# A change to a kernel

A Trainium2 kernel in Tile for eight cores. Each change is traced through the code before it is run; then its result is given, and at the end why.

## The inputs

From the reference program:

~~~python
kernel_name = 'mk_decoder_postln_d1_seqx_r4_7480cc'
~~~

The reference program's inputs, by name, type and shape, before any split over the cores:

~~~text
x: bfloat16 [16, 112, 512]
ctx_2048: bfloat16 [16, 375, 512]
L0_attn_gamma: bfloat16 [512]
L0_attn_beta: bfloat16 [512]
L0_attn_W1: bfloat16 [128, 512]
L0_attn_b1: bfloat16 [128]
L0_attn_W2: bfloat16 [64, 128]
L0_attn_b2: bfloat16 [64]
L0_attn_W3: bfloat16 [1, 64]
L0_attn_b3: bfloat16 [1]
L0_attn_Wqkv: bfloat16 [192, 512]
L0_attn_bqkv: bfloat16 [192]
L0_attn_Wout: bfloat16 [512, 64]
L0_attn_bout: bfloat16 [512]
L0_xattn_Wq: bfloat16 [512, 512]
L0_xattn_bq: bfloat16 [512]
L0_xattn_Wkv: bfloat16 [512, 1024]
L0_xattn_bkv: bfloat16 [1024]
L0_xattn_Wp: bfloat16 [512, 512]
L0_xattn_bp: bfloat16 [512]
L0_ffn_w1: bfloat16 [1408, 512]
L0_ffn_w2: bfloat16 [1408, 512]
L0_ffn_w3: bfloat16 [512, 1408]
~~~

## The kernel

This version passes the check below.

~~~python
import heapq
import math
from itertools import chain
import concourse.bass as bass
import concourse.tile as tile
from concourse import mybir
from concourse.kernels.custom_comms.mesh import (
    tile_mesh_allgather_device,
    tile_mesh_alltoall_device,
)
A = mybir.AluOpType
F = mybir.ActivationFunctionType
X = mybir.AxisListType.X
XY = mybir.AxisListType.XY
BF = mybir.dt.bfloat16
F16 = mybir.dt.float16
F32 = mybir.dt.float32
RG = [list(range(8))]
ALL = ("core_a", "core_b", "hbm")
S = 112
D = 512
NK = 6000
KT = 125
NT = 48
NG = 12
KR = 64
NTOP = 11
BLOCKS = [(0, 1), (1, 1), (2, 1), (3, 2), (5, 2), (7, 2), (9, 1), (10, 1), (11, 1), (12, 1), (13, 1)]
QB = 128
HQ = 896
SENT = -3.0e38
E_SCALE = 32768.0
LN_E = math.log(E_SCALE)
def input_shard_spec():
    return {
        "x": (ALL, None, None),
        "ctx_2048": (ALL, None, None),
        "L0_ffn_w1": (ALL, None),
        "L0_ffn_w2": (ALL, None),
        "L0_ffn_w3": (None, ALL),
    }
def bf16_round(v):
    import numpy as np
    u = np.array([v], np.float32).view(np.uint32)
    u = ((u + 0x7FFF + ((u >> 16) & 1)) >> 16) << 16
    return float(u.astype(np.uint32).view(np.float32)[0])
def kernel(tc, ins, outs):
    from contextlib import ExitStack
    with ExitStack() as st:
        K(tc, ins, outs, st).run()
class K:
    def __init__(self, tc, ins, outs, st):
        self.tc, self.nc, self.ins, self.out = tc, tc.nc, ins, outs[0]
        self.st = st
        pool = lambda name, bufs, **k: st.enter_context(tc.tile_pool(name=name, bufs=bufs, **k))
        self.c = pool("const", 1)
        self.w = pool("work", 2)
        self.sm = pool("small", 4)
        self.ep = pool("e16", 5)
        self.pro = None
    def main_pools(self):
        psum = lambda name, bufs: self.st.enter_context(
            self.tc.tile_pool(name=name, bufs=bufs, space=bass.MemoryType.PSUM, reuse_waits="tile"))
        self.mx = psum("mx", 2)
        self.ex = psum("ex", 3)
        self.small_pool = self.ex
        self.av = psum("av", 1)
        self.acc = self.av.tile([128, 2, 256], F32, name="acc")
    def wide(self, name):
        return self.mx.tile([128, 2, 512], F32, name=name, tag="mx")
    def bank(self, name, dtype=F32, tag="ms"):
        shape = [128, 512 if dtype == F32 else 1024]
        if self.pro is not None:
            return self.pro.tile(shape, dtype, name=name, tag=tag, bufs={"dp": 2, "kv": 2, "si": 1, "ms": 3}[tag])
        if self.small_pool is self.mx:
            t = self.wide(name)[:, 0]
            return t if dtype == F32 else t.bitcast(dtype)
        return self.ex.tile(shape, dtype, name=name, tag="ex")
    def run(self):
        drain = lambda gen: [None for _ in gen]
        self.setup()
        self.loads()
        with self.tc.tile_pool(name="pro", bufs=2, space=bass.MemoryType.PSUM) as self.pro:
            self.prologue()
        self.pro = None
        self.main_pools()
        E = mybir.EngineType
        with self.tc.manual_schedule(engines={E.PE, E.Activation, E.DVE, E.Pool}):
            self.cross()
            self.small_pool = self.ex
            drain(self.tail(1))
    def prologue(self):
        def take(gen, n=1):
            for _ in range(n):
                if next(gen, self) is self:
                    return False
            return True
        wm = self.bank("wm", tag="si")
        for _ in range(14):
            self.nc.tensor.matmul(wm[:], self.zerob[:, 0:128], self.zerob[:], start=True, stop=True)
        self.prep_l0()
        f0, kv = self.l0_front(0), self.kv_front()
        take(f0)
        self.prep_late()
        take(f0, 16)
        back = self.l0_back(0)
        f1, fw = self.l0_front(1), self.ffn_weights()
        take(fw, 2)
        self.prep_blocks()
        more, turn = True, 0
        while more or take(kv):
            for _ in range(3):
                more = take(f0) or take(back)
            take(kv)
            turn += 1
            take(f1, turn == 4)
        take(f1, 6)
        first = chain(f1, self.l0_back(1))
        self.rest = [(0, 1, 19, first), (3, 1, 400, self.v_back()), (27, 1, 400, self.v_sums()),
                     (20, 2, 400, first), (58, 1, 400, self.load_wp()), (70, 4, 400, fw)]
    def warm(self, n, src):
        for _ in range(n):
            self.nc.tensor.matmul(self.acc[:].rearrange("p a q -> p (a q)"), self.zerob[:, 0:128], src, start=True, stop=True)
    def at(self, dt, fn):
        self.seq += 1
        heapq.heappush(self.queue, (self.now + dt, self.seq, fn))
    def cross(self):
        self.queue, self.seq, self.now, self.pend = [], 0, 0, []
        self.warm(4, self.kS[:, 0, 238:750])
        ready = lambda m: (BLOCKS[m][0] + BLOCKS[m][1]) * NG + 9
        m, g, credit, tail, waiting = 0, 0, 0.0, None, []
        while m < len(BLOCKS) or self.queue or self.pend or waiting:
            now = self.now
            while self.queue and self.queue[0][0] <= now:
                heapq.heappop(self.queue)[2]()
            credit = min(credit + (1.12 if now < 117 else 1.25 if now < 14 * NG else 1.0), 2.0)
            steps = 0
            while m < len(BLOCKS) and now >= ready(m) and credit >= 1.0:
                credit -= 1.0
                steps += 1
                self.scores(m, g)
                waiting.append((m, g))
                if steps == 1 and now < 14 * NG:
                    self.max_unit(now // NG, now % NG)
                if self.pend:
                    self.pend.pop(0)()
                m, g = (m, g + 1) if g + 1 < NG * BLOCKS[m][1] else (m + 1, 0)
                if len(waiting) >= 4:
                    self.attend(*waiting.pop(0))
            if not steps:
                if now < 14 * NG:
                    self.max_unit(now // NG, now % NG)
                if self.pend:
                    self.pend.pop(0)()
                if waiting:
                    self.attend(*waiting.pop(0))
            if now == 14 * NG:
                tail = self.tail(0)
            for begin, every, end, gen in self.rest:
                if begin <= now < end and (now - begin) % every == 0:
                    next(gen, None)
            if tail is not None and m < len(BLOCKS):
                next(tail, None)
            self.now += 1
        for _ in tail:
            pass
    def setup(self):
        nc, c = self.nc, self.c
        self.zerob = c.tile([128, 512], BF, name="zerob")
        nc.vector.memset(self.zerob[:], 0.0)
        self.idf = c.tile([128, 128], F32, name="idf")
        nc.gpsimd.memset(self.idf[:], 1.0)
        nc.gpsimd.affine_select(
            out=self.idf[:], in_=self.idf[:], compare_op=A.is_equal, fill=0.0, base=0,
            pattern=[[-1, 128]], channel_multiplier=1,
        )
        self.idb = c.tile([128, 128], BF, name="idb")
        nc.vector.tensor_copy(self.idb[:], self.idf[:])
        self.nidb = c.tile([128, 128], BF, name="nidb")
        nc.vector.tensor_scalar(self.nidb[:], self.idf[:], -1.0, None, A.mult)
        self.offd = c.tile([128, 128], F32, name="offd")
        nc.vector.tensor_scalar(self.offd[:], self.idf[:], -1.0, 1.0, A.mult, A.add)
        self.onef = c.tile([128, 128], F32, name="onef")
        nc.vector.memset(self.onef[:], 1.0)
        self.oneb = c.tile([128, 128], BF, name="oneb")
        nc.vector.memset(self.oneb[:], 1.0)
        self.oneh = c.tile([128, 32], F16, name="oneh")
        nc.vector.memset(self.oneh[:], 1.0)
        self.magic = c.tile([128, 1], F32, name="magic")
        nc.vector.memset(self.magic[:], 1536.0)
        self.mhalf = c.tile([128, 1], F32, name="mhalf")
        nc.vector.memset(self.mhalf[:], -0.5)
    def loads(self):
        nc, c, i = self.nc, self.c, self.ins
        col = lambda ap: ap.unsqueeze(1)
        self.x_sb = c.tile([S, 2, D], BF, name="x_sb")
        nc.sync.dma_start(self.x_sb[:], i["x"].rearrange("b s d -> s b d"))
        self.W1 = c.tile([128, D], BF, name="W1", tag="wm0")
        nc.scalar.dma_start(self.W1[:], i["L0_attn_W1"][:, :])
        self.Wqkv = c.tile([128, 2, D], BF, name="Wqkv", tag="wm3")
        nc.scalar.dma_start(self.Wqkv[:, 0], i["L0_attn_Wqkv"][0:128, :])
        nc.scalar.dma_start(self.Wqkv[0:64, 1], i["L0_attn_Wqkv"][128:192, :])
        small = c.tile([128, 16], BF, name="small_b")
        nc.vector.memset(small[:], 0.0)
        nc.sync.dma_start(small[:, 0:4], i["L0_attn_gamma"].rearrange("(k p) -> p k", p=128))
        nc.sync.dma_start(small[:, 4:8], i["L0_attn_beta"].rearrange("(k p) -> p k", p=128))
        nc.sync.dma_start(small[:, 8:9], col(i["L0_attn_b1"][:]))
        nc.scalar.dma_start(small[0:64, 9:10], col(i["L0_attn_b2"][:]))
        nc.scalar.dma_start(small[64:128, 9:10], col(i["L0_attn_b2"][:]))
        nc.scalar.dma_start(small[:, 12:13], i["L0_attn_b3"][:].unsqueeze(0).broadcast_to([128, 1]))
        nc.scalar.dma_start(small[0:64, 13:14], i["L0_attn_W3"].rearrange("o g -> g o"))
        nc.scalar.dma_start(small[64:128, 13:14], i["L0_attn_W3"].rearrange("o g -> g o"))
        self.smallf = c.tile([128, 16], F32, name="small_f")
        nc.vector.tensor_copy(self.smallf[:, 0:9], small[:, 0:9])
        nc.vector.tensor_copy(self.smallf[:, 9:16], small[:, 9:16])
        self.small = small
        self.W2 = c.tile([64, 128], BF, name="W2")
        nc.sync.dma_start(self.W2[:], i["L0_attn_W2"][:, :])
        rows = c.tile([65, 1024], BF, name="rows")
        nc.sync.dma_start(rows[64:65, 512:704], i["L0_attn_bqkv"][:].unsqueeze(0))
        big = c.tile([128, 8192], BF, name="big", tag="s16")
        self.cx = big[:KT, 0:3072].rearrange("p (t d) -> p t d", t=6)
        ctxr = i["ctx_2048"].rearrange("b s d -> (b s) d").rearrange("(t p) d -> p t d", p=KT)
        self.Wkv = big[:, 3072:7168].rearrange("p (k c) -> p k c", k=4)
        wkv = i["L0_xattn_Wkv"].rearrange("(k p) c -> p k c", p=128)
        nc.sync.dma_start(self.cx[:, 0:3], ctxr[:, 0:3])
        nc.scalar.dma_start(self.Wkv[:, :, 0:512], wkv[:, :, 0:512])
        nc.sync.dma_start(rows[0:1, :], i["L0_xattn_bkv"][:].unsqueeze(0))
        nc.sync.dma_start(self.Wkv[:, :, 512:1024], wkv[:, :, 512:1024])
        nc.sync.dma_start(self.cx[:, 3:6], ctxr[:, 3:6])
        self.Wout = c.tile([128, 4, 64], BF, name="Wout")
        nc.sync.dma_start(self.Wout[:], i["L0_attn_Wout"].rearrange("(k p) c -> p k c", p=128))
        nc.sync.dma_start(rows[64:65, 0:512], i["L0_attn_bout"][:].unsqueeze(0))
        nc.sync.dma_start(rows[32:33, 0:512], i["L0_xattn_bq"][:].unsqueeze(0))
        nc.sync.dma_start(rows[32:33, 512:1024], i["L0_xattn_bp"][:].unsqueeze(0))
        self.brow = {
            "bk": (0, rows[0:1, 0:512]), "bv": (0, rows[0:1, 512:1024]),
            "bq": (32, rows[32:33, 0:512]), "bp": (32, rows[32:33, 512:1024]),
            "bout": (64, rows[64:65, 0:512]), "bqkv": (64, rows[64:65, 512:704]),
        }
        self.Wq = c.tile([128, 4, 512], BF, name="Wq")
        nc.sync.dma_start(self.Wq[:], i["L0_xattn_Wq"].rearrange("(k p) c -> p k c", p=128))
        self.w12 = c.tile([88, 2, 2, D], BF, name="w12", tag="w12")
        nc.sync.dma_start(self.w12[:, 0], i["L0_ffn_w1"].rearrange("(t p) d -> p t d", p=88))
        nc.sync.dma_start(self.w12[:, 1], i["L0_ffn_w2"].rearrange("(t p) d -> p t d", p=88))
        self.w3 = c.tile([128, 4, 176], BF, name="w3")
        nc.sync.dma_start(self.w3[:], i["L0_ffn_w3"].rearrange("(k p) h -> p k h", p=128))
    def bias(self, out, name, rows):
        p, row = self.brow[name]
        self.nc.tensor.matmul(out, self.oneb[p:p + 1, :rows], row, start=False, stop=True)
    def transpose4(self, dst, src, rows, cols=128, n=4, eng=None, tag="ms"):
        nc = self.nc
        p = self.bank("tp", BF, tag)
        pv = p[:].rearrange("p (n r) -> p n r", r=1024 // n)
        for k in range(n):
            nc.tensor.transpose(pv[:cols, k, :rows], src(k), self.idb[:rows, :rows])
        (eng or nc.scalar.copy)(dst, pv[:cols, :, :rows])
    def prep_l0(self):
        nc, c = self.nc, self.c
        self.W1T = c.tile([128, 4, 128], BF, name="W1T")
        self.transpose4(self.W1T[:], lambda k: self.W1[:, k * 128:(k + 1) * 128], 128, tag="dp")
        self.WqkvT = c.tile([128, 4, 192], BF, name="WqkvT")
        self.transpose4(self.WqkvT[:, :, 0:128], lambda k: self.Wqkv[:, 0, k * 128:(k + 1) * 128], 128, tag="kv")
        self.transpose4(self.WqkvT[:, :, 128:192], lambda k: self.Wqkv[0:64, 1, k * 128:(k + 1) * 128], 64, tag="kv")
    def prep_late(self):
        nc, c = self.nc, self.c
        self.W2T = c.tile([128, 64], BF, name="W2T")
        self.transpose4(self.W2T[:].unsqueeze(1), lambda k: self.W2[:], 64, n=1)
        self.WoutT = c.tile([64, 4, 128], BF, name="WoutT")
        self.transpose4(self.WoutT[:], lambda k: self.Wout[:, k, :], 128, cols=64)
        self.Z = c.tile([128, 226], BF, name="Z")
        nc.vector.memset(self.Z[:], 0.0)
        nc.vector.tensor_copy(self.Z[0:64, 111:112], self.small[0:64, 13:14])
        nc.vector.tensor_copy(self.Z[64:128, 113:114], self.small[64:128, 13:14])
        self.iota = c.tile([S, S], F32, name="iota")
        nc.gpsimd.iota(self.iota[:], pattern=[[1, S]], base=0, channel_multiplier=0, allow_small_or_imprecise_dtypes=True)
        self.iotab = c.tile([S, S], BF, name="iotab")
        nc.vector.tensor_copy(self.iotab[:], self.iota[:])
    def prep_blocks(self):
        nc, c = self.nc, self.c
        chi = bf16_round(LN_E)
        clo = bf16_round(LN_E - chi)
        self.mt = []
        for k in range(2):
            m = c.tile([128, 2, 64], BF, name=f"mt{k}")
            nc.gpsimd.memset(m[:], 0.0)
            nc.gpsimd.memset(m[:, :, 34:35], chi)
            nc.gpsimd.memset(m[:, :, 35:36], clo)
            self.mt.append(m)
        self.qT = [c.tile([128, HQ], BF, name=f"qT{h}") for h in range(2)]
        self.oS = [c.tile([64, HQ], BF, name=f"oS{h}") for h in range(2)]
        self.er = {}
        self.x1f = [c.tile([S, D], F32, name=f"x1f{h}") for h in range(2)]
    def ln_stats(self, y, eps=1e-5):
        nc = self.nc
        stt = self.sm.tile([S, 6], F32, name="ln_st")
        mv = self.sm.tile([S, 2], F32, name="ln_mv")
        nc.vector.bn_stats(stt[:], y)
        nc.vector.bn_aggr(mv[:], stt[:])
        ve = self.sm.tile([S, 1], F32, name="ln_ve")
        rs = self.sm.tile([S, 1], F32, name="ln_rs")
        self.tc.keep_in_program_order(nc.gpsimd.tensor_scalar(ve[:], mv[:, 1:2], eps, 1.0, A.add, A.mult))
        nc.gpsimd.tensor_tensor(rs[:], ve[:], self.mhalf[:S], A.pow)
        return mv[:, 0:1], rs[:]
    def ln_hops(self, y, eps=1e-5):
        nc = self.nc
        stt = self.sm.tile([S, 6], F32, name="ln_st")
        mv = self.sm.tile([S, 2], F32, name="ln_mv")
        ve = self.sm.tile([S, 1], F32, name="ln_ve")
        rs = self.sm.tile([S, 1], F32, name="ln_rs")
        nc.vector.bn_stats(stt[:], y)
        yield
        nc.vector.bn_aggr(mv[:], stt[:])
        yield
        nc.gpsimd.tensor_scalar(ve[:], mv[:, 1:2], eps, 1.0, A.add, A.mult)
        yield
        nc.gpsimd.tensor_tensor(rs[:], ve[:], self.mhalf[:S], A.pow)
        yield
        return mv[:, 0:1], rs[:]
    def ln_apply(self, out, y, ms):
        self.nc.vector.tensor_scalar(out, y, ms[0], ms[1], A.subtract, A.mult)
    def l0_front(self, h):
        nc, w = self.nc, self.w
        x = self.x_sb[:, h, :]
        ms = self.ln_stats(x)
        xh = w.tile([S, D], BF, name="xh", tag="t16", bufs=6)
        self.ln_apply(xh[:], x, ms)
        p = self.bank("xTp", BF)
        pv = p[:].rearrange("p (n r) -> p n r", r=256)
        for k in range(4):
            nc.tensor.transpose(pv[:, k, :S], xh[:, k * 128:(k + 1) * 128], self.idb[:S, :S])
        xnT = w.tile([128, 4, S], BF, name="xnT")
        for k in range(4):
            nc.vector.tensor_scalar(xnT[:, k], pv[:, k, :S], self.smallf[:, k:k + 1],
                                    self.smallf[:, 4 + k:5 + k], A.mult, A.add)
        hp = self.bank("hp")
        for k in range(4):
            nc.tensor.matmul(hp[:S, 0:128], xnT[:, k], self.W1T[:, k], start=k == 0, stop=k == 3)
        hrow = w.tile([128, 128], BF, name="hrow")
        nc.gpsimd.memset(hrow[96:], 0.0)
        nc.scalar.copy(hrow[:S], hp[:S, 0:128])
        hq = self.bank("hq")
        for k in range(4):
            nc.tensor.matmul(hq[:, 0:S], self.W1T[:, k], xnT[:, k], start=k == 0, stop=k == 3)
        nhT = w.tile([128, S], BF, name="nhT")
        aT = w.tile([128, S], F32, name="aT")
        nc.vector.tensor_scalar(nhT[:], hq[:, 0:S], -1.0, None, A.mult)
        nc.vector.tensor_scalar(aT[:], hq[:, 0:S], self.smallf[:, 8:9], None, A.add)
        vp = self.bank("vp")
        for k in range(4):
            nc.tensor.matmul(vp[:S, 0:192], xnT[:, k], self.WqkvT[:, k], start=k == 0, stop=False)
        self.bias(vp[:S, 0:192], "bqkv", S)
        q0 = w.tile([S, 64], F32, name="q0")
        nc.vector.tensor_scalar(q0[:], vp[:S, 0:64], 1.0 / math.sqrt(2.0), None, A.mult)
        kv0 = w.tile([S, 128], BF, name="kv0")
        nc.scalar.copy(kv0[:], vp[:S, 64:192])
        yield
        if h == 0:
            sim = self.bank("sim", tag="si")
        else:
            simT = self.c.tile([S, S], F32, name="simT")
        prs, r2s = {}, {}
        def first(g):
            pr = prs[g] = w.tile([128, 2, 448], BF, name="pr", tag="pr", bufs=3)
            dp = self.bank("dp", tag="dp")
            i0 = 8 * g
            nc.tensor.matmul(dp[:, 0:448].rearrange("p (i j) -> p i j", j=S), hrow[:],
                             self.idb[:, i0:i0 + 4].unsqueeze(2).broadcast_to([128, 4, S]), start=True, stop=False)
            nc.tensor.matmul(dp[:, 0:448].rearrange("p (i j) -> p i j", j=S), hrow[:],
                             self.nidb[:, :S].unsqueeze(1).broadcast_to([128, 4, S]), start=False, stop=True)
            nc.scalar.activation(pr[:, 0], dp[:, 0:448], F.Relu, bias=self.smallf[:, 8:9])
            for u in range(4):
                ii = i0 + 4 + u
                nc.vector.tensor_scalar(pr[:, 1, u * S:(u + 1) * S], nhT[:], aT[:, ii:ii + 1], 0.0, A.add, A.max)
        def first_half(g, cc):
            if cc == 0:
                prs[g] = w.tile([128, 2, 448], BF, name="pr", tag="pr", bufs=3)
            dp = self.bank("dp", tag="dp")
            i0 = 8 * g + 4 * cc
            nc.tensor.matmul(dp[:, 0:448].rearrange("p (i j) -> p i j", j=S), hrow[:],
                             self.idb[:, i0:i0 + 4].unsqueeze(2).broadcast_to([128, 4, S]), start=True, stop=False)
            nc.tensor.matmul(dp[:, 0:448].rearrange("p (i j) -> p i j", j=S), hrow[:],
                             self.nidb[:, :S].unsqueeze(1).broadcast_to([128, 4, S]), start=False, stop=True)
            nc.scalar.activation(prs[g][:, cc], dp[:, 0:448], F.Relu, bias=self.smallf[:, 8:9])
        def middle(g):
            p2 = self.bank("p2", tag="kv")
            pr = prs.pop(g)
            for cc in range(2):
                for half in range(2):
                    nc.tensor.matmul(p2[64 * half:64 * half + 64, cc * 224:(cc + 1) * 224], self.W2T[:],
                                     pr[:, cc, half * 224:(half + 1) * 224], start=True, stop=True)
            r2 = r2s[g] = w.tile([128, 448], BF, name="r2")
            if g % 3 == 0 and self.pro is not None:
                nc.vector.tensor_scalar(r2[:], p2[:, 0:448], self.smallf[:, 9:10], 0.0, A.add, A.max)
            else:
                nc.scalar.activation(r2[:], p2[:, 0:448], F.Relu, bias=self.smallf[:, 9:10])
        def last(g):
            r2 = r2s.pop(g)
            for cc in range(2):
                for u in range(2):
                    i = 8 * g + 4 * cc + u
                    nc.tensor.matmul(sim[:S, 0:S], self.Z[:, 111 - i:223 - i], r2[:, (2 * cc + u) * S:(2 * cc + u + 1) * S],
                                     start=(g == 0 and cc == 0 and u == 0), stop=(g == 13 and cc == 1 and u == 1))
        def last_columns(g):
            r2 = r2s.pop(g)
            st = self.bank("st", tag="si")
            for cc in range(2):
                for u in range(2):
                    o = 4 * cc + u
                    nc.tensor.matmul(st[:S, o:o + 3:2], r2[:, (2 * cc + u) * S:(2 * cc + u + 1) * S], self.Z[:, 111:114:2],
                                     start=True, stop=True)
            nc.scalar.copy(simT[:, 8 * g:8 * g + 8], st[:S, 0:8])
        for g in range(16):
            if g < 14 and self.pro is not None:
                first(g)
            elif g < 14:
                first_half(g, 0)
                yield
                first_half(g, 1)
            if 1 <= g < 15:
                middle(g - 1)
            if g >= 2:
                (last if h == 0 else last_columns)(g - 2)
            yield
        if h == 1:
            yield
            sim = self.bank("sim")
            nc.tensor.transpose(sim[:S, :S], simT[:], self.idf[:S, :S])
            ssb = w.tile([S, S], F32, name="ssb", bufs=1)
            nc.scalar.copy(ssb[:], sim[:S, :S])
            sim = ssb
            yield
        s1 = w.tile([S, S], F32, name="s1", bufs=1)
        nc.vector.scalar_tensor_tensor(s1[:], sim[:S, :S], self.smallf[:S, 12:13], self.offd[:S, :S], A.add, A.mult)
        s2 = w.tile([S, S], F32, name="s2", bufs=1)
        m8 = self.sm.tile([S, 2, 8], F32, name="m8")
        ix = self.sm.tile([S, 2, 8], mybir.dt.uint32, name="ix")
        ixf = self.sm.tile([S, 2, 8], F32, name="ixf")
        nc.vector.max(m8[:, 0], s1[:])
        nc.vector.max_index(ix[:, 0], m8[:, 0], s1[:])
        nc.vector.match_replace(s2[:], m8[:, 0], s1[:], SENT)
        nc.vector.max(m8[:, 1], s2[:])
        nc.vector.max_index(ix[:, 1], m8[:, 1], s2[:])
        nc.vector.tensor_copy(ixf[:], ix[:])
        yield
        NA = 8
        both = self.c.tile([S, 2, NTOP, S], BF, name="ohsel", tag="wp")
        oh, selT = both[:, 0], both[:, 1]
        for r in range(NTOP):
            nc.vector.tensor_scalar(oh[:, r], self.iotab[:], ixf[:, r // 8, r % 8:r % 8 + 1], None, A.is_equal)
            if h and r == 5:
                yield
        yield
        tr = [self.bank("selT", BF), self.bank("selT", BF)]
        for r in range(NTOP):
            nc.tensor.transpose(tr[r // NA][:S, r % NA * 128:r % NA * 128 + S], oh[:, r], self.idb[:S, :S])
        trv = [t[:S].rearrange("p (r i) -> p r i", i=128)[:, :, :S] for t in tr]
        nc.scalar.copy(selT[:, 0:NA], trv[0])
        (nc.vector.tensor_copy if h == 0 else nc.scalar.copy)(selT[:, NA:NTOP], trv[1][:, 0:NTOP - NA])
        yield
        side = nc.vector if h == 0 else nc.gpsimd
        pq = w.tile([S, NTOP, 64], F32, name="pq", bufs=1)
        if h == 0:
            parts = [(0, NA), (NA, NTOP)]
            gx = self.bank("gx")
            def gather(a, name):
                g = self.bank(name, tag="kv")
                for r in range(NTOP):
                    t, o = (g, r * 64) if r < NA else (gx, a * 256 + (r - NA) * 64)
                    nc.tensor.matmul(t[:S, o:o + 64], selT[:, r], kv0[:, a * 64:a * 64 + 64], start=True, stop=True)
                return [g[:S, 0:NA * 64].rearrange("p (r c) -> p r c", c=64),
                        gx[:S, a * 256:a * 256 + (NTOP - NA) * 64].rearrange("p (r c) -> p r c", c=64)]
            ks = gather(0, "gk")
        else:
            parts = [(0, NTOP)]
            gsb = self.c.tile([S, NTOP, 128], F32, name="gsb", tag="s8")
            for lo in range(0, NTOP, 4):
                hi = min(lo + 4, NTOP)
                g = self.bank("gkv")
                for r in range(lo, hi):
                    nc.tensor.matmul(g[:S, (r - lo) * 128:(r - lo + 1) * 128], selT[:, r], kv0[:], start=True, stop=True)
                nc.scalar.copy(gsb[:, lo:hi].rearrange("p r c -> p (r c)"), g[:S, 0:(hi - lo) * 128])
                yield
            ks, vs = [gsb[:, :, 0:64]], [gsb[:, :, 64:128]]
        yield
        for (lo, hi), src in zip(parts, ks):
            side.tensor_tensor(pq[:, lo:hi], src, q0[:].unsqueeze(1).broadcast_to([S, hi - lo, 64]), A.mult)
        sc = w.tile([S, NTOP, 32], F32, name="sc0", bufs=1)
        pqv = pq[:].rearrange("p r (h d) -> p r h d", d=2)
        side.tensor_tensor(sc[:], pqv[:, :, :, 0], pqv[:, :, :, 1], A.add)
        yield
        if h == 0:
            vs = gather(1, "gv")
        nm = self.sm.tile([S, 32], F32, name="nm32")
        nc.vector.tensor_reduce(nm[:], sc[:].rearrange("p r h -> p h r"), X, A.max)
        nc.vector.tensor_tensor(sc[:], sc[:], nm[:].unsqueeze(1).broadcast_to([S, NTOP, 32]), A.subtract)
        e0 = w.tile([S, NTOP, 32], F32, name="e0", bufs=1)
        if h:
            yield
        nc.scalar.activation(e0[:], sc[:], F.Exp)
        yield
        yield
        sm = self.sm.tile([S, 32], F32, name="sm32")
        nc.vector.tensor_reduce(sm[:], e0[:].rearrange("p r h -> p h r"), X, A.add)
        for (lo, hi), src in zip(parts, vs):
            side.tensor_tensor(pqv[:, lo:hi], src.rearrange("p r (h d) -> p r h d", d=2, h=32),
                                    e0[:, lo:hi].unsqueeze(3).broadcast_to([S, hi - lo, 32, 2]), A.mult)
        if h:
            yield
        o0 = w.tile([S, 32, 2], F32, name="o0", bufs=1)
        nc.vector.tensor_reduce(o0[:].rearrange("p h d -> p (h d)"), pq[:].rearrange("p r c -> p c r"), X, A.add)
        rc = self.sm.tile([S, 32], F32, name="rc32")
        nc.vector.reciprocal(rc[:], sm[:])
        self.ao = w.tile([S, 32, 2], BF, name="ao")
        nc.vector.tensor_tensor(self.ao[:], o0[:], rc[:].unsqueeze(2).broadcast_to([S, 32, 2]), A.mult)
        yield
    def l0_back(self, h):
        nc, w = self.nc, self.w
        tp = self.bank("aoTp", BF)
        nc.tensor.transpose(tp[:64, :S], self.ao[:].rearrange("p h d -> p (h d)"), self.idb[:S, :S])
        aoT = w.tile([64, S], BF, name="aoT")
        nc.scalar.copy(aoT[:], tp[:64, :S])
        yield
        op = self.bank("op")
        nc.tensor.matmul(op[:S], aoT[:], self.WoutT[:].rearrange("p a b -> p (a b)"), start=True, stop=False)
        self.bias(op[:S], "bout", S)
        if self.pro is None:
            ops = w.tile([S, D], F32, name="ops", tag="t32", bufs=6)
            nc.scalar.copy(ops[:], op[:S])
            op = ops
            yield
        y = w.tile([S, D], F32, name="y", tag="t32", bufs=6)
        nc.vector.scalar_tensor_tensor(y[:], self.x_sb[:, h], 2.0, op[:S], A.mult, A.add)
        if self.pro is None:
            ms = yield from self.ln_hops(y[:])
        else:
            ms = self.ln_stats(y[:])
        x1b = w.tile([S, D], BF, name="x1b", tag="t16", bufs=6)
        self.ln_apply(x1b[:], y[:], ms)
        yield
        self.ln_apply(self.x1f[h][:], y[:], ms)
        x1T = w.tile([128, 4, S], BF, name="x1T")
        self.transpose4(x1T[:], lambda k: x1b[:, k * 128:(k + 1) * 128], S)
        yield
        qp = self.bank("qp")
        for k in range(4):
            nc.tensor.matmul(qp[:S], x1T[:, k], self.Wq[:, k], start=k == 0, stop=False)
        self.bias(qp[:S], "bq", S)
        if self.pro is None:
            qps = w.tile([S, D], F32, name="qps", tag="t32", bufs=6)
            nc.scalar.copy(qps[:], qp[:S])
            qp = qps
            yield
        qd = w.tile([S, 16, 2, 32], BF, name="qd", tag="t32", bufs=6)
        nc.gpsimd.memset(qd[:], 0.0)
        scale = 1.0 / math.sqrt(32.0)
        am = self.sm.tile([S, 16], F32, name="q_am")
        qv = qp[:S].rearrange("p (h d) -> p h d", d=32)
        nc.vector.tensor_reduce(am[:], qv, X, A.max, apply_absolute_value=True)
        yield
        sc = self.sm.tile([S, 16], F32, name="q_sc")
        nc.vector.tensor_scalar(sc[:], am[:], scale / 127.0, 1e-8, A.mult, A.max)
        iv = self.sm.tile([S, 16], F32, name="q_iv")
        nc.vector.reciprocal(iv[:], sc[:])
        nc.vector.tensor_scalar(iv[:], iv[:], scale, None, A.mult)
        yield
        t1 = w.tile([S, 16, 32], F32, name="q_t1", tag="t32", bufs=6)
        (nc.vector if h == 0 else nc.gpsimd).tensor_tensor(t1[:], qv, iv[:].unsqueeze(2).broadcast_to([S, 16, 32]), A.mult)
        yield
        t2 = w.tile([S, 16, 32], BF, name="q_t2", tag="t16", bufs=6)
        nc.vector.tensor_scalar(t2[:], t1[:], 12582912.0, -12582912.0, A.add, A.add)
        nc.vector.tensor_tensor(qd[:, :, 0], t2[:], sc[:].unsqueeze(2).broadcast_to([S, 16, 32]), A.mult)
        yield
        tq = self.bank("qTp", BF)
        qdf = qd[:].rearrange("p h u d -> p (h u d)")
        for s in range(8):
            nc.tensor.transpose(tq[:, s * S:(s + 1) * S], qdf[:, s * 128:(s + 1) * 128], self.idb[:S, :S])
        qs = w.tile([128, 8, S], BF, name="qs", tag="t32", bufs=6)
        nc.scalar.copy(qs[:], tq[:, 0:HQ].rearrange("p (s i) -> p s i", i=S))
        yield
        tile_mesh_alltoall_device(self.tc, self.qT[h][:].rearrange("p (r i) -> p r i", i=S), qs[:], replica_groups=RG)
        yield
    def kv_front(self):
        nc, c, w = self.nc, self.c, self.w
        self.kS = kS = c.tile([128, 8, 6 * KT], BF, name="kS", tag="s12a")
        t4s = [c.tile([KT, 8, 2, 64], BF, name=f"k_t4{k}") for k in range(2)]
        for t4 in t4s:
            nc.gpsimd.memset(t4[:], 0.0)
            nc.gpsimd.memset(t4[:, :, :, 32:36], 1.0)
        vS = c.tile([KT, 8, 7, 64], BF, name="vS", tag="s6")
        cTs = {}
        def turn(t):
            cT = cTs[t] = w.tile([128, 4, KT], BF, name="cT")
            self.transpose4(cT[:], lambda k: self.cx[:, t, k * 128:(k + 1) * 128], KT)
        def project(t):
            cT = cTs.pop(t)
            kp, vp = self.bank("kp", tag="dp"), self.bank("vvp", tag="kv")
            for k in range(4):
                nc.tensor.matmul(kp[:KT], cT[:, k], self.Wkv[:, k, 0:512], start=k == 0, stop=False)
            self.bias(kp[:KT], "bk", KT)
            for k in range(4):
                nc.tensor.matmul(vp[:KT], cT[:, k], self.Wkv[:, k, 512:1024], start=k == 0, stop=False)
            self.bias(vp[:KT], "bv", KT)
            nc.scalar.copy(vS[:, :, t, :], vp[:KT].rearrange("p (s c) -> p s c", c=64))
            am = self.sm.tile([KT, 16], F32, name="k_am")
            kv = kp[:KT].rearrange("p (h d) -> p h d", d=32)
            nc.vector.tensor_reduce(am[:], kv, X, A.max, apply_absolute_value=True)
            sc = self.sm.tile([KT, 16], F32, name="k_sc")
            nc.vector.tensor_scalar(sc[:], am[:], 1.0 / 127.0, 1e-8, A.mult, A.max)
            iv = self.sm.tile([KT, 16], F32, name="k_iv")
            nc.vector.reciprocal(iv[:], sc[:])
            t1 = w.tile([KT, 16, 32], F32, name="k_t1", tag="t32", bufs=6)
            nc.vector.tensor_tensor(t1[:], kv, iv[:].unsqueeze(2).broadcast_to([KT, 16, 32]), A.mult)
            t2 = w.tile([KT, 16, 32], F16, name="k_t2", tag="t16", bufs=6)
            nc.gpsimd.tensor_scalar(t2[:], t1[:], 1.0, 1536.0, A.mult, A.add)
            t3 = w.tile([KT, 16, 32], F16, name="k_t3", tag="t16", bufs=6)
            nc.gpsimd.tensor_scalar(t3[:], t2[:], -1536.0, 1.0, A.add, A.mult)
            nc.gpsimd.tensor_tensor(t4s[t % 2][:].rearrange("p s a d -> p (s a) d")[:, :, 0:32], t3[:],
                                    sc[:].unsqueeze(2).broadcast_to([KT, 16, 32]), A.mult)
        def turn_keys(t):
            t4 = t4s[t % 2][:].rearrange("p s a d -> p (s a d)")
            self.transpose4(kS[:, :, t * KT:(t + 1) * KT], lambda s: t4[:, s * 128:(s + 1) * 128], KT, n=8)
        turn(0)
        for t in range(8):
            if t + 1 < 6:
                turn(t + 1)
            if t >= 2:
                turn_keys(t - 2)
            if t < 6:
                project(t)
            yield
        self.kT = c.tile([128, NK], BF, name="kT")
        self.vr = c.tile([KT, 8, 7 * 64], BF, name="vr")
        tile_mesh_alltoall_device(self.tc, self.kT[:].rearrange("p (r n) -> p r n", r=8), kS[:], replica_groups=RG)
        for s in range(0, 8, 4):
            nc.vector.tensor_reduce(vS[:, s:s + 4, 6], vS[:, s:s + 4, 0:6].rearrange("p s t c -> p s c t"), X, A.max,
                                    apply_absolute_value=True)
        tile_mesh_alltoall_device(self.tc, self.vr[:], vS[:].rearrange("p s t c -> p s (t c)"), replica_groups=RG)
        yield
    def v_back(self):
        nc, c, w = self.nc, self.c, self.w
        v = self.vr[:].rearrange("p r (t c) -> p r t c", c=64)
        am = w.tile([KT, 64], F32, name="v_am")
        nc.vector.tensor_reduce(am[:], v[:, :, 6].rearrange("p r c -> p c r"), X, A.max)
        yield
        yield
        tp = self.bank("v_tp", tag="kv")
        nc.tensor.transpose(tp[:64, :KT], am[:], self.idf[:KT, :KT])
        self.sv = c.tile([128, 1], F32, name="sv")
        nc.vector.memset(self.sv[:], 1.0)
        nc.vector.tensor_reduce(self.sv[:64], tp[:64, :KT], X, A.max)
        nc.vector.tensor_scalar(self.sv[:64], self.sv[:64], 1.0 / 127.0, 1e-8, A.mult, A.max)
        self.nsv = c.tile([64, 1], F32, name="nsv")
        nc.vector.tensor_scalar(self.nsv[:], self.sv[:64], -1024.0, None, A.mult)
        yield
        iv = self.sm.tile([64, 1], F32, name="v_iv")
        nc.vector.reciprocal(iv[:], self.sv[:64])
        dg = w.tile([64, 64], F32, name="v_dg")
        nc.vector.tensor_scalar(dg[:], self.idf[:64, :64], iv[:], None, A.mult)
        yield
        yield
        bp = self.bank("v_bp", tag="kv")
        nc.tensor.matmul(bp[:KT, 0:64], self.onef[:64, :KT], dg[:], start=True, stop=True)
        ib = w.tile([KT, 64], F32, name="v_ib")
        nc.vector.tensor_copy(ib[:], bp[:KT, 0:64])
        yield
        self.vq = c.tile([KT, NT, 64], F16, name="vq")
        t1s, t2s = {}, {}
        for q in range(10):
            if q < 8:
                t1 = t1s[q] = w.tile([KT, 6, 64], F32, name="v_t1", tag="t32", bufs=6)
                (nc.vector if q % 2 else nc.gpsimd).tensor_tensor(
                    t1[:], v[:, q, 0:6], ib[:].unsqueeze(1).broadcast_to([KT, 6, 64]), A.mult)
            if 1 <= q < 9:
                t2 = t2s[q - 1] = w.tile([KT, 6, 64], F16, name="v_t2", tag="t16", bufs=6)
                nc.scalar.activation(t2[:], t1s.pop(q - 1)[:], F.Identity, bias=self.magic[:KT])
            if q >= 2:
                nc.gpsimd.tensor_scalar(self.vq[:, (q - 2) * 6:(q - 1) * 6], t2s.pop(q - 2)[:], -1536.0, 1.0, A.add, A.mult)
            yield
        yield
    def v_sums(self):
        nc, c = self.nc, self.c
        cp = self.bank("cs")
        for q in range(6):
            nc.tensor.matmul(cp[0:1], self.oneh[:KT, 0:1], self.vq[:, q * 8:(q + 1) * 8].rearrange("p t c -> p (t c)"),
                             start=q == 0, stop=q == 5)
        row = self.w.tile([1, 512], F32, name="v_row", bufs=1)
        nc.scalar.copy(row[:], cp[0:1])
        yield
        total = self.sm.tile([1, 64], F32, name="v_total")
        nc.vector.tensor_reduce(total[:], row[:].rearrange("p (t c) -> p c t", c=64), X, A.add)
        yield
        yield
        cp = self.bank("cs")
        nc.tensor.matmul(cp[:64, 0:1], total[:], self.onef[0:1, 0:1], start=True, stop=True)
        self.nC = c.tile([128, 1], F32, name="nC")
        nc.vector.memset(self.nC[:], 0.0)
        nc.scalar.activation(self.nC[:64], cp[:64, 0:1], F.Identity, scale=self.nsv[:64])
        yield
    def ffn_weights(self):
        nc, c, w = self.nc, self.c, self.w
        part = c.tile([128, 3], F32, name="w_part")
        nc.vector.memset(part[:], 0.0)
        jk = w.tile([128, 1024], BF, name="w_jk", tag="t32", bufs=6)
        for j in range(2):
            nc.scalar.activation(jk[:88], self.w12[:, j].rearrange("p a b -> p (a b)"), F.Abs, accum_out=part[:88, j:j + 1])
        nc.scalar.activation(jk[:, 0:704], self.w3[:].rearrange("p a b -> p (a b)"), F.Abs, accum_out=part[:, 2:3])
        tp = self.bank("w_tp", tag="kv")
        nc.tensor.matmul(tp[:, 0:3], self.onef[:], part[:], start=True, stop=True)
        mine = c.tile([128, 3], F32, name="w_mine")
        nc.vector.tensor_copy(mine[:], tp[:, 0:3])
        yield
        every = c.tile([128, 8, 3], F32, name="w_every")
        tile_mesh_allgather_device(self.tc, every[:], mine[:], "R p f -> S p R f", replica_groups=RG)
        th = c.tile([128, 3], F32, name="w_th")
        nc.vector.tensor_reduce(th[:], every[:].rearrange("p r f -> p f r"), X, A.add)
        nc.vector.tensor_scalar(th[:], th[:], 0.5 / (1408 * 512), 0.5e-8, A.mult, A.add)
        nth = c.tile([128, 3], F32, name="w_nth")
        nc.vector.tensor_scalar(nth[:], th[:], -1.0, None, A.mult)
        yield
        def tern(dst, src, rows, j):
            lo = w.tile([128, 1024], BF, name="w_lo", tag="t32", bufs=6)
            n = 1024 if rows == 88 else 704
            nc.vector.tensor_scalar(lo[:rows, :n], src, nth[:rows, j:j + 1], None, A.is_lt)
            yield
            nc.vector.scalar_tensor_tensor(dst, src, th[:rows, j:j + 1], lo[:rows, :n], A.is_gt, A.subtract)
            yield
        wms = []
        for j in range(2):
            wq = w.tile([88, 2, D], BF, name="w_q", tag="t32", bufs=6)
            yield from tern(wq[:].rearrange("p a b -> p (a b)"), self.w12[:, j].rearrange("p a b -> p (a b)"), 88, j)
            wm = c.tile([128, 4, 176], BF, name=f"w_m{j}", tag=f"wm{j}")
            for t in range(2):
                self.transpose4(wm[:, :, t * 88:(t + 1) * 88], lambda k: wq[:, t, k * 128:(k + 1) * 128], 88, tag="kv")
                yield
            wms.append(wm)
        wq = w.tile([128, 4, 176], BF, name="w_q3", tag="t32", bufs=6)
        yield from tern(wq[:].rearrange("p a b -> p (a b)"), self.w3[:].rearrange("p a b -> p (a b)"), 128, 2)
        wm = c.tile([88, 2, 512], BF, name="w_m3", tag="wm3")
        for t in range(2):
            self.transpose4(wm[:, t].rearrange("p (a b) -> p a b", a=4), lambda k: wq[:, k, t * 88:(t + 1) * 88], 128, cols=88, tag="kv")
            yield
        yield
        self.wT = []
        for j in range(2):
            wT = c.tile([128, 8, 704], BF, name=f"wT{j}", tag=("s12a", "s12b")[j])
            tile_mesh_allgather_device(self.tc, wT[:], wms[j][:].rearrange("p a b -> p (a b)"), "R p f -> S p R f", replica_groups=RG, stream="w")
            self.wT.append(wT)
            yield
        self.w3T = c.tile([88, 8, 1024], BF, name="w3T", tag="s16")
        tile_mesh_allgather_device(self.tc, self.w3T[:], wm[:].rearrange("p a b -> p (a b)"), "R p f -> S p R f", replica_groups=RG, stream="w")
        yield
    def max_unit(self, n, u):
        nc = self.nc
        qT, cols = self.qT[n // 7], slice(n % 7 * QB, (n % 7 + 1) * QB)
        if u == 0:
            self.nm6 = self.sm.tile([128, 2, NG], F32, name="nm6")
        t = self.wide("sA")
        for a in range(2):
            p = 64 * a
            nc.tensor.matmul(t[:, a, 0:500], qT[p:p + KR, cols], self.kT[p:p + KR, u * 500:(u + 1) * 500], start=True, stop=True)
        nc.vector.tensor_reduce(self.nm6[:, :, u], t[:, :, 0:500], X, A.max, negate=True)
        if u < NG - 1:
            return
        nm6, mt = self.nm6, self.mt[n % 2]
        nm = self.sm.tile([128, 2], F32, name="nm")
        def turn():
            tp = self.bank("mtp", BF)
            nc.tensor.transpose(tp[:, 0:128], mt[:].rearrange("p a b -> p (a b)"), self.idb[:])
            for o in (32, 96):
                nc.scalar.copy(qT[o:o + 4, cols], tp[o:o + 4, 0:128])
        self.at(1, lambda: nc.vector.tensor_reduce(nm[:], nm6[:], X, A.min))
        self.at(2, lambda: nc.vector.tensor_copy(mt[:, :, 32], nm[:]))
        self.at(3, lambda: nc.vector.tensor_tensor(mt[:, :, 33], nm[:], mt[:, :, 32], A.subtract))
        self.at(4, lambda: self.pend.append(turn))
    def scores(self, m, g):
        nc = self.nc
        n, nb = BLOCKS[m]
        nq = nb * QB
        qT, cols = self.qT[n // 7], slice(n % 7 * QB, (n % 7 + nb) * QB)
        e = self.ep.tile([KT, 2, 512], F16, name="e")
        last = self.now >= 14 * NG
        if last:
            exw = self.wide("exW")
            ex = [exw[:, 0], exw[:, 1]]
        else:
            ex = [self.ex.tile([128, 512], F32, name=nm, tag="ex") for nm in ("exA", "exB")]
        for t in range(4 // nb):
            kt = 4 // nb * g + t
            for a in range(2):
                nc.tensor.matmul(ex[a][:KT, t * nq:(t + 1) * nq], self.kT[64 * a:64 * a + KR, kt * KT:(kt + 1) * KT],
                                 qT[64 * a:64 * a + KR, cols], start=True, stop=True)
        if last:
            nc.scalar.activation(e[:], exw[:KT], F.Exp)
        else:
            for a in range(2):
                nc.scalar.activation(e[:, a], ex[a][:KT], F.Exp)
        r = self.ep.tile([KT, 2, 512], F16, name="r")
        (nc.vector if last else nc.gpsimd).tensor_scalar(r[:], e[:], 255.0 / E_SCALE, 1024.0, A.mult, A.add)
        self.er[m, g] = (e, r)
    def attend(self, m, g):
        nc = self.nc
        nb = BLOCKS[m][1]
        nq = nb * QB
        e, r = self.er.pop((m, g))
        av = self.acc[:, m % 2, 0:nq]
        for t in range(4 // nb):
            kt = 4 // nb * g + t
            ts = slice(t * nq, (t + 1) * nq)
            fl = dict(start=kt == 0, stop=kt == NT - 1)
            nc.tensor.matmul(av[64:96], self.oneh[:KT], e[:, 0, ts], **fl)
            nc.tensor.matmul(av[96:128], self.oneh[:KT], e[:, 1, ts], **fl)
            nc.tensor.matmul(av[0:32], self.vq[:, kt, 0:32], r[:, 0, ts], **fl)
            nc.tensor.matmul(av[32:64], self.vq[:, kt, 32:64], r[:, 1, ts], **fl)
        if g == NG * nb - 1:
            self.finish_block(m)
    def finish_block(self, m):
        nc, w = self.nc, self.w
        n, nb = BLOCKS[m]
        nq = nb * QB
        av = self.acc[:, m % 2, 0:nq]
        cols = slice(n % 7 * QB, (n % 7 + nb) * QB)
        sb = w.tile([128, 2, 128], F32, name="av_sb")
        if self.now >= 14 * NG:
            rc = w.tile([64, 2, 128], F32, name="rcs")
            flat = lambda t: t[:, 0:nb].rearrange("p j q -> p (j q)")
            def scale():
                nc.vector.tensor_tensor(self.oS[n // 7][:, cols], flat(sb[0:64]), flat(rc), A.mult)
                if n + nb == 14:
                    self.at(1, lambda: self.send_o(1))
            nc.scalar.activation(flat(sb), av, F.Identity, bias=self.nC[:], scale=self.sv[:])
            self.at(1, lambda: nc.vector.reciprocal(flat(rc), flat(sb[64:128])))
            self.at(2, lambda: nc.vector.tensor_scalar(flat(rc), flat(rc), E_SCALE / 255.0, 1e-8, A.mult, A.max))
            self.at(3, scale)
            return
        sums = self.sm.tile([128, 2, 2], F32, name="sums")
        rc = self.sm.tile([128, 2, 2], F32, name="rc")
        rcx = w.tile([128, 2, 2, 32], F32, name="rcx")
        rbs = w.tile([64, 2, 128], F32, name="rbs")
        def turn():
            tp = self.bank("s_tp")
            for j in range(nb):
                nc.tensor.transpose(tp[:, j * 64:(j + 1) * 64], sb[64:128, j], self.idf[64:128, 64:128])
            nc.scalar.copy(sums[:, 0:nb], tp[:, 0:nb * 64].rearrange("p (j a c) -> p j a c", j=nb, a=2)[:, :, :, 0])
            self.at(2, lambda: nc.vector.reciprocal(rc[:, 0:nb], sums[:, 0:nb]))
            self.at(3, lambda: nc.vector.tensor_scalar(rc[:, 0:nb], rc[:, 0:nb], E_SCALE / 255.0, 1e-8, A.mult, A.max))
            self.at(4, lambda: nc.gpsimd.tensor_copy(
                rcx[:, 0:nb], rc[:, 0:nb].unsqueeze(3).broadcast_to([128, nb, 2, 32])))
            self.at(7, lambda: self.pend.append(spread))
        def spread():
            rb = self.bank("rbp")
            for j in range(nb):
                nc.tensor.matmul(rb[:64, j * 128:(j + 1) * 128], rcx[:, j].rearrange("p a b -> p (a b)"),
                                 self.idf[:], start=True, stop=True)
            nc.scalar.copy(rbs[:, 0:nb].rearrange("p j q -> p (j q)"), rb[:64, 0:nq])
            self.at(1, scale)
        def scale():
            nc.gpsimd.tensor_tensor(self.oS[n // 7][:, cols], sb[:64, 0:nb].rearrange("p j q -> p (j q)"),
                                    rbs[:, 0:nb].rearrange("p j q -> p (j q)"), A.mult)
            if n + nb == 7:
                self.at(1, lambda: self.send_o(0))
        nc.scalar.activation(sb[:, 0:nb].rearrange("p j q -> p (j q)"), av, F.Identity, bias=self.nC[:], scale=self.sv[:])
        self.at(1, lambda: self.pend.append(turn))
    def load_wp(self):
        nc, c, i = self.nc, self.c, self.ins
        self.Wp = c.tile([64, 8, 512], BF, name="Wp", tag="wp")
        nc.sync.dma_start(self.Wp[:], i["L0_xattn_Wp"].rearrange("(r p) c -> p r c", p=64))
        yield
    def send_o(self, h):
        if h == 0:
            self.oR = self.c.tile([64, 2, 8, S], BF, name="oR", tag="w12")
        tile_mesh_alltoall_device(self.tc, self.oR[:, h], self.oS[h][:].rearrange("p (r i) -> p r i", i=S), replica_groups=RG)
    def tail(self, h):
        nc, w = self.nc, self.w
        pp = self.bank("pp")
        p, row = self.brow["bp"]
        nc.tensor.matmul(pp[:S], self.oneb[p:p + 1, :S], row, start=True, stop=False)
        if h == 1:
            nc.tensor.matmul(pp[:S], self.idf[:S, :S], self.x1f[h][:], start=False, stop=False)
            self.warm(4, self.zerob[:])
        for r in range(8):
            nc.tensor.matmul(pp[:S], self.oR[:, h, r], self.Wp[:, r], start=False, stop=r == 7)
        if h == 1:
            self.warm(9, self.zerob[:])
        yield
        y = pp[:S]
        if h == 0:
            ysb = w.tile([S, D], F32, name="y", tag="t32", bufs=6)
            y = ysb[:]
            nc.vector.tensor_tensor(y, self.x1f[h][:], pp[:S], A.add)
            yield
        ms = yield from self.ln_hops(y)
        x2b = w.tile([S, D], BF, name="x1b", tag="t16", bufs=6)
        self.ln_apply(x2b[:], y, ms)
        yield
        x2f = w.tile([S, D], F32, name="x2f", tag="t32", bufs=6)
        self.ln_apply(x2f[:], y, ms)
        x2T = w.tile([128, 4, S], BF, name="x1T")
        tp = self.bank("tp", BF)
        pv = tp[:].rearrange("p (n r) -> p n r", n=4)
        for k in range(4):
            nc.tensor.transpose(pv[:, k, :S], x2b[:, k * 128:(k + 1) * 128], self.idb[:S, :S])
        yield
        nc.scalar.copy(x2T[:, 0:2], pv[:, 0:2, :S])
        nc.vector.tensor_copy(x2T[:, 2:4], pv[:, 2:4, :S])
        yield
        hid = self.c.tile([88, 16, S], BF, name="hid", tag="s6")
        fp = None
        ps = {}
        for g in range(12):
            if g < 8:
                p = ps[g] = self.bank("f12")
                pv = p[:, 0:448].rearrange("p (j t i) -> p j t i", j=2, t=2)
                for t in range(2):
                    for j in range(2):
                        wv = self.wT[j][:].rearrange("p r (k h) -> p r k h", k=4)
                        for k in range(4):
                            nc.tensor.matmul(pv[:88, j, t], wv[:, g, k, t * 88:t * 88 + 88], x2T[:, k], start=k == 0, stop=k == 3)
                th = w.tile([88, 224], F32, name="th", tag="t32", bufs=6)
                nc.scalar.activation(th[:], p[:88, 0:224], F.Tanh, scale=0.5)
                ps[g] = (p, th)
            if 1 <= g < 9:
                p, th = ps.pop(g - 1)
                nc.vector.scalar_tensor_tensor(hid[:, 2 * g - 2:2 * g].rearrange("p a b -> p (a b)"), th[:], 1.0,
                                               p[:88, 224:448], A.add, A.mult)
            if h == 1 and g == 0:
                fp = self.wide("fp")[:, 0]
            if h == 0 and g == 8:
                fp = self.bank("fp")
            if h == 1:
                ns = range(2 * g - 6, 2 * g - 4) if 3 <= g < 11 else ()
            else:
                ns = range(4 * g - 32, 4 * g - 28) if g >= 8 else ()
            for n in ns:
                nc.tensor.matmul(fp[:S], hid[:, n], self.w3T[:, n // 2, (n % 2) * 512:(n % 2) * 512 + 512], start=n == 0, stop=n == 15)
            yield
        y3 = w.tile([S, D], F32, name="y", tag="t32", bufs=6)
        nc.vector.scalar_tensor_tensor(y3[:], fp[:S], 0.5, x2f[:], A.mult, A.add)
        yield
        ms = yield from self.ln_hops(y3[:])
        x3 = w.tile([S, D], BF, name="x3", tag="t16", bufs=6)
        self.ln_apply(x3[:], y3[:], ms)
        yield
        xa = self.c.tile([S, 8, D], BF, name=f"xa{h}", tag="s8")
        tile_mesh_allgather_device(self.tc, xa[:], x3[:], "R p c -> S p R c", replica_groups=RG)
        ov = self.out.rearrange("(r two) i d -> two i r d", two=2)
        nc.sync.dma_start(ov[h, :, 0:4], xa[:, 0:4])
        (nc.scalar if h else nc.sync).dma_start(ov[h, :, 4:8], xa[:, 4:8])
        yield
~~~

## The check

Each version is built for the chip and then run in the instruction-level simulator with its race detector on. The run must end, and the outputs must be finite and agree with the reference within bounds. A version can fail by a data race, a semaphore race, a deadlock, NaN or inf, wrong values, a read of memory that it has not written, or a refusal by the build. The simulator fills memory that was never written with NaN and refuses most reads of bytes that still belong to an earlier tile. Tile gives a tile its slot at its first write; tiles of one tag take their slots in the order in which the code first writes them, while other ready work may be reordered; a deadlock over slots is found when the kernel is built.

## Change 1, to the kernel above

~~~diff
--- before.py
+++ after.py
@@ -56,7 +56,7 @@
         self.c = pool("const", 1)
         self.w = pool("work", 2)
         self.sm = pool("small", 4)
-        self.ep = pool("e16", 5)
+        self.ep = pool("e16", 6)
         self.pro = None
     def main_pools(self):
         psum = lambda name, bufs: self.st.enter_context(
@@ -145,8 +145,9 @@
                 if self.pend:
                     self.pend.pop(0)()
                 m, g = (m, g + 1) if g + 1 < NG * BLOCKS[m][1] else (m + 1, 0)
-                if len(waiting) >= 4:
-                    self.attend(*waiting.pop(0))
+                if len(waiting) >= 4 + (m >= 6):
+                    for _ in range(1 + (m >= 6)):
+                        self.attend(*waiting.pop(0))
             if not steps:
                 if now < 14 * NG:
                     self.max_unit(now // NG, now % NG)
@@ -673,7 +674,10 @@
                     t1[:], v[:, q, 0:6], ib[:].unsqueeze(1).broadcast_to([KT, 6, 64]), A.mult)
             if 1 <= q < 9:
                 t2 = t2s[q - 1] = w.tile([KT, 6, 64], F16, name="v_t2", tag="t16", bufs=6)
-                nc.scalar.activation(t2[:], t1s.pop(q - 1)[:], F.Identity, bias=self.magic[:KT])
+                if q % 4 == 1:
+                    nc.gpsimd.tensor_scalar(t2[:], t1s.pop(q - 1)[:], 1.0, 1536.0, A.mult, A.add)
+                else:
+                    nc.scalar.activation(t2[:], t1s.pop(q - 1)[:], F.Identity, bias=self.magic[:KT])
             if q >= 2:
                 nc.gpsimd.tensor_scalar(self.vq[:, (q - 2) * 6:(q - 1) * 6], t2s.pop(q - 2)[:], -1536.0, 1.0, A.add, A.mult)
             yield
~~~

### Trace

1. Hunks in order.
 - `pool("e16", 6)`: SBUF pool holding tags `e` and `r`, each `[KT, 2, 512]` F16; one more slot per tag.
 - `cross`: the attend threshold becomes 5 and two blocks are popped per trip once `m >= 6`; touches `waiting`, `er`, `acc`.
 - `v_back`: for q % 4 == 1 (q = 1, 5) the rounding into `v_t2` moves from ScalarE to GpSimd; touches tags `t32`, `t16`.

2. Pop loop. Before `m >= 6` the test is `len(waiting) >= 4` with one pop, as before. From m = 6: lengths go 4, 5, then two pops leave 3; so 4, 5, 3 again. `pop(0)` on an empty list cannot occur, since at least 5 entries are present. At the end m reaches 11, and the `if not steps` branch drains singly until `waiting` is empty.

3. Is accumulation order disturbed? FIFO order is kept, so every `attend(m, g)` precedes `attend(m+1, 0)`. `acc` is `[128, 2, 256]` F32 = 2048 bytes, one bank, both halves. A pair can hold (m, last) and (m+1, 0). The latter's `start=kt == 0` clears written bits in the bank, but block m has issued all its matmuls by then, and bits, not data, are cleared (the Trainium skill's PSUM page). `finish_block(m)` issues its activation before the next matmul, and same-bank accesses of two engines are serialized by Tile. This closes.

4. Can slots deadlock? At most five (e, r) pairs are live when `attend` starts, against six slots. Each `scores` call first-writes e then r in code order, and `attend` of the oldest pair never needs a later pair. No cycle follows.

5. Do timed readers move? `send_o(0)` hangs on block 4 (`n + nb == 7`). Its last attends are issued while m is 5 or less, or singly in the drain branch before that; its schedule is not delayed. `tail(0)` is made at now = 168, as before. Blocks from 5 on finish at most about a trip apart from the old schedule; the end drain still runs `send_o(1)` from `queue` before `drain(self.tail(1))`.

6. GpSimd rounding. `t1` is F32 SBUF, `t2` F16 SBUF, immediates 1.0 and 1536.0: no PSUM operand. Values sit within about ±127, so 1536 + v lands in 1409..1663, where F16 spacing is 1, as with `k_t2`. It is the same sum that ScalarE made with `magic`. At q = 1, `t1s.pop(0)` was written in the previous trip on GpSimd; at q = 5, `t1s.pop(4)` likewise. `vq` for q-2 reads a `t2` written a trip earlier. Tile orders these edges. Closed.

7. Does SBUF hold the growth? Per slot 2·512·2 = 2048 bytes; two tags give +4096 bytes. The kernel reuses tags heavily (`s16`, `s12a`, `w12`, `wp`), so a byte sum is due, padded to 32.
 - const, large: zerob 1024, idf/offd/onef 1536, idb/nidb/oneb 768, x_sb 2048, wm0/wm1/wm3 4864, rows 2048, s16 16384, Wout 512, Wq 4096, w12 4096, w3 1408, the four transposed weights 3712, qT+oS 7168, x1f 4096, wp 8192, s8 8192, s12a 12000, s12b 11264, k_t4 4096, s6 7168, kT 12000, vr 7168, vq 6144; with the small tiles (Z, iota, iotab, mt, simT, W2 and the rest) about 132,896.
 - work: t16 6144, t32 12288, pr 5376, pq 2816, sc0+e0 2816, v_row 2048, av_sb/rcs/rbs 6144, rcx 1024, and the doubled remainder; total 52,800.
 - small: 1568 × 4 = 6272.
 - e16: 5 × 4096 = 20,480 before, 24,576 after.

8. Before: 132,896 + 52,800 + 6272 + 20,480 = 212,448. After: 216,544. The Trainium skill's SBUF page gives about 208 KiB usable on trn2 after the 16 KiB descriptor scratch, that is 212,992. The old kernel fits with 544 bytes spare; the new one exceeds by 3552. All four pools are opened in `__init__` and stay open, so no lifetime split rescues it. Any SBUF staging inside the collective helpers is not printed and would only add.

9. Weighing: the loop, the slots and the GpSimd op trace clean. The sixth `e16` slot overruns the partition on every schedule, at allocation, before any run. The remaining doubt is whether the scratch carveout is fully reserved in this build. The forecast is a refusal for lack of space.

Verdict before the run: the build refuses it (chance of passing: 24 in 100).

### Result

The version was refused by the build.

~~~text
ValueError: Not enough space for pool "e16" with 24 kb per partition, max_allocated=0 in MemoryType.SB. There was 20.375 kb per partition left
Pool allocated at kernel.py:69
~~~

## Trying a fix

Steps 7 to 9 found this: `e16` asks for 24 kb where 20.375 kb is left, 3.625 kb short. At most five (e, r) pairs are live, so five slots, 20 kb, serve the threshold of 5 and the double pop; only the `pool` line is at fault.

~~~diff
--- before.py
+++ after.py
@@ -57,5 +57,5 @@
         self.w = pool("work", 2)
         self.sm = pool("small", 4)
-        self.ep = pool("e16", 6)
+        self.ep = pool("e16", 5)
         self.pro = None
     def main_pools(self):
~~~

Five slots take 20 kb and leave 0.375 kb. From `m >= 6`, `waiting` grows 3, 4, 5 and two pops return it to 3 before the next `scores`, so a sixth pair never needs a slot ahead of the `attend` that frees one. The new risk is that no slot is spare at length five, but the order per engine has no cycle. The GpSimd rounding repeats the `k_t2` form. A second hidden fault seems unlikely. Chance of passing: 90 in 100.

The patched version passed the check.

The run passed: five slots fit, and the build found no deadlock with the threshold of 5, the double pop and the GpSimd rounding kept. The patched version was not run on a chip. The memory demand itself falls, so the patch cures the fault for the check. It gives up the sixth slot, hence any chance for a next `e` and `r` to be written while five pairs are live. No run tested the loop hunk or the rounding hunk alone.

## Why change 1 failed

A pool takes, for each of its tags, the slots of that tag times its padded size, and a pool that stays open gives nothing back. The message supplies the space rule, and the code the sizes. `const`, `work` and `small` are entered on the same ExitStack in `__init__` as this pool. Before the change only a margin of 384 bytes protected these lines.

On a chip. The build refuses this version, so no program exists and nothing reaches a chip.

The trace in hindsight. The forecast was right. Steps 7 and 8 decided it by adding the pools in bytes; their sums recount exactly. Step 8 is false in "fits with 544 bytes spare" and "exceeds by 3552": the message gives 20,864 bytes left, so 384 spare and 3712 over. Step 1 is false in "two blocks are popped per trip": two `(m, g)` groups are popped, each time `waiting` reaches 5, which is every second score while no trip without a score comes between. Step 7 is loose in "the doubled remainder": `ssb`, `s1`, `s2` and `o0` have `bufs=1`, 1600 bytes in all, though its total counts them rightly. On the doubt of step 9, the printed tiles and the 20,864 bytes left come to 212,832 of 229,376, so 16,544 bytes went elsewhere; that fits a full 16 KiB of scratch plus 160 bytes. Step 8 leaves staging in the collective helpers open; the 160 bytes may lie there, but no line shows it. The refused version never ran, so steps 2 to 6 were not tested in it. The patched version passed with the same loop and the same GpSimd rounding, which bears those steps out together. It had one slot per tag fewer than step 4 counts, and five slots for five live pairs proved enough.

To carry over. When a change raises the bufs of a long-lived SBUF pool, multiply the added slots by the summed sizes of the tags that have no `bufs` of their own, and add all open pools in bytes against about 208 KiB per partition; here one more slot cost 4096 bytes with 384 free.
